# A change to a kernel

A Trainium2 kernel in Tile. Each change is traced through the code before it is run; then its result is given, and at the end why.

## The inputs

From the reference program:

~~~python
kernel_name = 'mk_flamingo_gated_d4_seqx_r4_ef3dc3'
~~~

The reference program's inputs, by name, type and shape:

~~~text
x: float32 [8, 256, 256]
ctx_1024: float32 [8, 256, 256]
mask_1x1xSxS2_bk1: bool [1, 1, 256, 256]
mask_BxS2_bf0: bool [8, 256]
g_xattn: float32 [4]
g_ffn: float32 [4]
L0_xattn_Wq: float32 [256, 256]
L0_xattn_Wk: float32 [256, 256]
L0_xattn_Wv: float32 [256, 256]
L0_xattn_Wo: float32 [256, 256]
L0_ffn_Wr: float32 [256, 8]
L0_ffn_br: float32 [8]
L0_ffn_W_up: float32 [4, 256, 682]
L0_ffn_b_up: float32 [4, 682]
L0_ffn_W_down: float32 [8, 682, 256]
L0_ffn_b_down: float32 [8, 256]
L1_xattn_Wq_w: float32 [256, 256]
L1_xattn_Wq_b: float32 [256]
L1_xattn_Wk_w: float32 [256, 256]
L1_xattn_Wk_b: float32 [256]
L1_xattn_Wv_w: float32 [256, 256]
L1_xattn_Wv_b: float32 [256]
L1_xattn_Wo_w: float32 [256, 256]
L1_xattn_Wo_b: float32 [256]
L1_ffn_rhs: float32 [256, 256]
L2_xattn_wq: float32 [256, 256]
L2_xattn_bq: float32 [256]
L2_xattn_wk: float32 [256, 256]
L2_xattn_bk: float32 [256]
L2_xattn_wv: float32 [256, 256]
L2_xattn_bv: float32 [256]
L2_xattn_wo: float32 [256, 256]
L2_xattn_bo: float32 [256]
L2_ffn_w1_w: float32 [1024, 256]
L2_ffn_w1_s: float32 [1024]
L2_ffn_w2_w: float32 [1024, 256]
L2_ffn_w2_s: float32 [1024]
L2_ffn_h1_w: float32 [1024, 1024]
L2_ffn_h1_s: float32 [1024]
L2_ffn_h2_w: float32 [1024, 1024]
L2_ffn_h2_s: float32 [1024]
L2_ffn_w3_w: float32 [256, 1024]
L2_ffn_w3_s: float32 [256]
L3_xattn_Wq: float32 [256, 256]
L3_xattn_bq: float32 [256]
L3_xattn_Wkv: float32 [256, 512]
L3_xattn_bkv: float32 [512]
L3_xattn_Wo: float32 [256, 256]
L3_xattn_bo: float32 [256]
L3_ffn_router_w: float32 [8, 256]
L3_ffn_w1: float32 [8, 256, 1024]
L3_ffn_w2: float32 [8, 1024, 256]
~~~

## The kernel

This version passes the check below. Parts that the changes do not touch are left out, as marked.

~~~python
from contextlib import ExitStack
import numpy as np
import concourse.bass as bass
import concourse.tile as tile
from concourse import mybir
from concourse.masks import make_identity
from concourse._compat import with_exitstack
F32 = mybir.dt.float32
BF16 = mybir.dt.bfloat16
I32 = mybir.dt.int32
U8 = mybir.dt.uint8
AF = mybir.ActivationFunctionType
ALU = mybir.AluOpType
AX = mybir.AxisListType
PSUM = bass.MemoryType.PSUM
P = 128
B, S, D = 8, 256, 256
N = B * S
NT = N // P
H, DK = 16, 16
HP = 32
NG = 4
E = 8
F0 = 682
F0C = [(c * P, min(P, F0 - c * P)) for c in range((F0 + P - 1) // P)]
TOPK0 = N // E
HID = 1024
CAP3 = int(1.25 * N / E * 2)
R_KEYMASK = DK
R_MAX = DK + 1
BIG = -1.0e30
RND = 12582912.0
@with_exitstack
def flamingo_kernel(ctx: ExitStack, tc: tile.TileContext, a: dict, out: bass.AP):
    nc = tc.nc
    const = ctx.enter_context(tc.tile_pool(name="const", bufs=1))
    xp = ctx.enter_context(tc.tile_pool(name="x", bufs=1))
    wp = ctx.enter_context(tc.tile_pool(name="w_attn", bufs=1))
    fw = ctx.enter_context(tc.tile_pool(name="w_ffn", bufs=2))
    lp = ctx.enter_context(tc.tile_pool(name="ln", bufs=2))
    ps_s = ctx.enter_context(tc.tile_pool(name="ps_s", bufs=2, space=PSUM))
    ps_m = ctx.enter_context(tc.tile_pool(name="ps_m", bufs=2, space=PSUM))
    ps_o = ctx.enter_context(tc.tile_pool(name="ps_o", bufs=2, space=PSUM))
    def psum_s(name):
        return ps_s.tile([P, 2, 2, 256], F32, tag="s", name=name)
    def psum_m(name):
        return ps_m.tile([P, 512], F32, tag="m", name=name)
    def psum_o(name):
        return ps_o.tile([P, 512], F32, tag="o", name=name)
    x_t = []
    for i in range(NT):
        t = xp.tile([P, D], F32, tag=f"x{i}", name=f"x{i}")
        nc.sync.dma_start(out=t, in_=a["x"][i * P : (i + 1) * P, :])
        x_t.append(t)
    ident = const.tile([P, P], F32, tag="ident", name="ident")
    make_identity(nc, ident)
    ident_b = const.tile([P, P], BF16, tag="ident_b", name="ident_b")
    nc.vector.tensor_copy(ident_b, ident)
    ones_b = const.tile([P, P], BF16, tag="ones_b", name="ones_b")
    nc.vector.memset(ones_b, 1.0)
    ones_f = const.tile([P, P], F32, tag="ones_f", name="ones_f")
    nc.vector.memset(ones_f, 1.0)
    tri_b = const.tile([P, P], BF16, tag="tri_b", name="tri_b")
    nc.gpsimd.affine_select(
        out=tri_b, in_=ones_b, compare_op=ALU.is_gt, fill=0.0, base=0,
        pattern=[[1, P]], channel_multiplier=-1,
    )
    desc = const.tile([P, E], F32, tag="desc", name="desc")
    nc.gpsimd.iota(desc, pattern=[[-1, E]], base=E, channel_multiplier=0, allow_small_or_imprecise_dtypes=True)
    tg = const.tile([P, 8], F32, tag="tg", name="tg")
    nc.scalar.dma_start(out=tg, in_=a["gates"].partition_broadcast(P))
    nc.scalar.activation(tg, tg, AF.Tanh)
    lnT = [xp.tile([P, 2, 512], F32, tag=f"lnT{i}", name=f"lnT{i}") for i in range(4)]
    def load_attn(l):
        w = {}
        for n, rows, cols in (("wq", 2, NG * P), ("wk", 2, NG * P), ("wv", 2, D), ("wo", NG, D)):
            w[n] = wp.tile([P, rows, cols], F32, tag=n, name=f"{n}{l}")
            nc.sync.dma_start(out=w[n], in_=a[f"{n}{l}"].rearrange("(c p) n -> p c n", p=P))
        for n in ("qb", "kb"):
            w[n] = wp.tile([P, NG], F32, tag=n, name=f"{n}{l}")
            nc.sync.dma_start(out=w[n], in_=a[f"{n}{l}"])
        if l > 0:
            for n in ("vb", "ob"):
                w[n] = wp.tile([1, D], F32, tag=n, name=f"{n}{l}")
                nc.sync.dma_start(out=w[n], in_=a[f"{n}{l}"])
        return w
    w_att = load_attn(0)
    ctxT = []
    for b in range(B):
        t = xp.tile([P, 2, S], F32, tag=f"ctxT{b}", name=f"ctxT{b}")
        nc.scalar.dma_start(
            out=t, in_=a["ctxT"][:, b * S : (b + 1) * S].rearrange("(c p) n -> p c n", p=P)
        )
        ctxT.append(t)
    mb0, mb0T = [const.tile([P, 2, 256], BF16, tag=n, name=n) for n in ("mb0", "mb0T")]
    nan0 = const.tile([P, S], F32, tag="nan0", name="nan0")
    for dst, n in ((mb0, "mask0"), (mb0T, "mask0T")):
        u = lp.tile([P, 2, 256], U8, tag="mask_u8", name=f"{n}_u8")
        nc.scalar.dma_start(out=u, in_=a[n].rearrange("(t p) k -> p t k", p=P))
        if n == "mask0T":
            m01 = lp.tile([P, 2, 256], BF16, tag="mask_b", name="mask_b", bufs=1)
            nc.vector.tensor_copy(m01, u)
            ps = psum_m("masked0")[:, 0:S]
            for kt in range(2):
                nc.tensor.matmul(ps, ones_b, m01[:, kt, :], start=(kt == 0), stop=(kt == 1))
            nc.vector.tensor_scalar(nan0, ps, float(S), None, ALU.is_lt)
        nc.vector.tensor_scalar(dst, u, BIG, None, ALU.mult)
    nc.vector.reciprocal(nan0, nan0)
    nc.vector.tensor_scalar(nan0, nan0, 0.0, None, ALU.mult)
    u2 = const.tile([P, B, S], U8, tag="mask2_u8", name="mask2_u8")
    nc.scalar.dma_start(out=u2, in_=a["mask2"].partition_broadcast(P))
    nan2 = const.tile([P, B], F32, tag="nan2", name="nan2")
    nc.vector.tensor_reduce(nan2, u2, axis=AX.X, op=ALU.min)
    nc.vector.tensor_scalar(nan2, nan2, -1.0, 1.0, ALU.mult, ALU.add)
    nc.vector.reciprocal(nan2, nan2)
    nc.vector.tensor_scalar(nan2, nan2, 0.0, None, ALU.mult)
    emask = const.tile([1, P], BF16, tag="emask", name="emask")
    nc.vector.memset(emask, 0.0)
    nc.vector.memset(emask.rearrange("p (j r) -> p j r", r=HP)[:, :, R_KEYMASK], 1.0)
    sel = const.tile([P, 4, HP], F32, tag="sel", name="sel")
    nc.vector.tensor_copy(
        sel,
        ident.rearrange("p (j r) -> p j r", r=HP)[:, :, DK : DK + 1].to_broadcast([P, 4, HP]),
    )
    nms = [const.tile([P, 2, NG, P], F32, tag=f"nm{k}", name=f"nm{k}") for k in range(2)]
    for nm in nms:
        nc.gpsimd.memset(nm, 0.0)
    def layernorm(n, each=None):
        mv = lp.tile([P, NT, 2], F32, tag="ln_mv", name=f"mv{n}")
        for i in range(NT):
            st = lp.tile([P, 6], F32, tag="ln_st", name=f"st{n}_{i}", bufs=4)
            nc.vector.bn_stats(st, x_t[i])
            nc.vector.bn_aggr(mv[:, i, :], st)
        rs = lp.tile([P, NT], F32, tag="ln_rs", name=f"rs{n}")
        nc.vector.tensor_scalar(rs, mv[:, :, 1], 1e-5, None, ALU.add)
        nc.scalar.activation(rs, rs, AF.Sqrt)
        nc.vector.reciprocal(rs, rs)
        for b in range(B):
            if each is None:
                ps = psum_m(f"lnps{n}_{b}").rearrange("p (c t n) -> p c t n", c=2, t=2)
            for t in range(2):
                i = 2 * b + t
                xn = lp.tile([P, D], F32, tag="xn", name=f"xn{n}_{i}", bufs=3)
                nc.vector.tensor_scalar(
                    xn, x_t[i], mv[:, i, 0:1], rs[:, i : i + 1], ALU.subtract, ALU.mult
                )
                if each is not None:
                    each(i, xn)
                    continue
                for c in range(2):
                    nc.tensor.transpose(ps[:, c, t, :], xn[:, c * P : (c + 1) * P], ident)
            if each is None:
                nc.scalar.copy(
                    lnT[b // 2][:, :, (b % 2) * S : (b % 2 + 1) * S],
                    ps.rearrange("p c t n -> p c (t n)"),
                )
    @with_exitstack
    def attention(ctx, l, mode, w):
        ap2 = ctx.enter_context(tc.tile_pool(name=f"attn{l}", bufs=2))
        sm = ctx.enter_context(tc.tile_pool(name=f"attn_small{l}", bufs=2))
        if mode == "head":
            sp = ctx.enter_context(tc.tile_pool(name=f"scores{l}", bufs=6))
        else:
            ep = ctx.enter_context(tc.tile_pool(name=f"exps{l}", bufs=2))
        Vs = [ap2.tile([P, 2, H, HP], F32, tag=f"V{k}", bufs=1, name=f"V{l}_{k}") for k in range(2)]
        for V in Vs:
            nc.gpsimd.memset(V[:, :, :, DK:], 0.0)
            if mode == "key":
                nc.gpsimd.memset(V[:, :, :, DK : DK + 1], 1.0)
        def project(b):
            xb = lnT[b // 2][:, :, (b % 2) * S : (b % 2 + 1) * S]
            qT = ap2.tile([P, NG, S], F32, tag="qT", name=f"qT{l}_{b}")
            kT = ap2.tile([P, NG, S], F32, tag="kT", name=f"kT{l}_{b}")
            V = Vs[b % 2]
            masked = l == 2
            if masked:
                mrow = sm.tile([1, S], BF16, tag="mrow", name=f"mrow{b}")
                nc.vector.tensor_scalar(mrow, u2[0:1, b, :], BIG, None, ALU.mult)
            for g in range(NG):
                ps = psum_m(f"qk{l}_{b}_{g}")
                for c in range(2):
                    nc.tensor.matmul(
# ... lines 183 to 185 left out
                for c in range(2):
                    nc.tensor.matmul(
                        ps[:, S:], w["wk"][:, c, g * P : (g + 1) * P], ctxT[b][:, c, :],
                        start=(c == 0), stop=(c == 1 and not masked),
                    )
                if masked:
                    nc.tensor.matmul(
                        ps[:, S:], emask, mrow, start=False, stop=True
                    )
                nc.scalar.activation(qT[:, g, :], ps[:, 0:S], AF.Identity, bias=w["qb"][:, g : g + 1])
                nc.vector.tensor_scalar(kT[:, g, :], ps[:, S:], w["kb"][:, g : g + 1], None, ALU.add)
            ps = psum_m(f"v{l}_{b}").rearrange("p (t n) -> p t n", t=2)
            for t in range(2):
# ... lines 199 to 207 left out
        def units():
            return [(g, jp) for g in range(NG) for jp in range(2)]
# ... lines 210 to 234 left out
        def put_maxima(b, qT):
            nm = nms[b % 2]
            for gp in range(2):
                ps = psum_m(f"nmT{l}_{b}_{gp}")
                for k in range(4):
                    nc.tensor.transpose(
                        ps[:, k * P : (k + 1) * P], nm[:, k % 2, 2 * gp + k // 2, :], ident
                    )
                q2 = qT[:, 2 * gp : 2 * gp + 2, :].rearrange("p g n -> p (g n)")
                nc.vector.tensor_tensor(q2, q2, ps, ALU.add)
        def scores(b, g, jp, qT, kT, rows):
            ps = psum_s(f"sc{l}_{b}_{g}_{jp}")
            masked = mode == "key" and l == 0
# ... lines 248 to 262 left out
            return ps
        def weighted(po, g, heads, v_of, e_of, cols=slice(0, S)):
            for kt in range(2):
                for j in heads:
                    nc.tensor.matmul(
                        po[j * HP : (j + 1) * HP, g % 2, cols], v_of(j, kt), e_of(j, kt),
                        start=(kt == 0), stop=(kt == 1),
                    )
        def psum_av(b, gp):
            return psum_o(f"av{l}_{b}_{gp}").rearrange("p (g n) -> p g n", g=2)
        def finish(b, oT):
            po = psum_m(f"po{l}_{b}").rearrange("p (t n) -> p t n", t=2)
            for t in range(2):
                for g in range(NG):
                    nc.tensor.matmul(
                        po[:, t, :], oT[:, g, t * P : (t + 1) * P], w["wo"][:, g, :],
                        start=(g == 0), stop=(g == NG - 1 and l == 0),
                    )
                if l > 0:
                    nc.tensor.matmul(po[:, t, :], ones_f[0:1, :], w["ob"], start=False, stop=True)
                xi = x_t[2 * b + t]
                nc.vector.scalar_tensor_tensor(xi, po[:, t, :], tg[:, l : l + 1], xi, ALU.mult, ALU.add)
        def out_tile(b):
            return ap2.tile([P, NG, S], F32, tag="oT", name=f"oT{l}_{b}")
        def key_first(b):
            qT, kT, V = project(b)
            maxima(b, qT, kT)
            return qT, kT, V
        def key_second(b, qT, kT, V):
# ... lines 292 to 294 left out
            def second(g, jp, e):
# ... lines 296 to 302 left out
                if g % 2 == 1 and jp == 1:
# ... lines 304 to 307 left out
                    r = sm.tile([P, 2 * S], F32, tag="rden", name=f"rden{l}_{b}_{g}")
# ... lines 309 to 318 left out
            for g, jp in units():
                ps = scores(b, g, jp, qT, kT, R_MAX + 1)
                e = ep.tile([P, 2, 2, 256], F32, tag="e", name=f"e{l}_{b}_{g}_{jp}")
# ... lines 322 to 327 left out
        def head_first(b):
            qT, kT, V = project(b)
            sc = {
                (qh, kt): sp.tile([P, H, P], F32, tag="sc", name=f"sc{l}_{b}_{qh}_{kt}")
# ... lines 332 to 340 left out
            for (qh, kt), s in sc.items():
                m = sm.tile([P, P], F32, tag="hm", name=f"hm{l}_{b}_{qh}_{kt}")
# ... lines 343 to 345 left out
                z = sm.tile([P, P], F32, tag="hz", name=f"hz{l}_{b}_{qh}_{kt}")
# ... lines 347 to 364 left out
        def query_first(b):
            return project(b)
        def query_second(b, qT, kT, V):
            oT = out_tile(b)
            po = {}
            def second(g, jp, e, v):
                if g % 2 == 0 and jp == 0:
                    po[0] = psum_av(b, g // 2)
                weighted(
                    po[0], g, (2 * jp, 2 * jp + 1),
                    lambda j, kt: v[:, j % 2, kt, :],
                    lambda j, kt: e[:, j % 2, kt, :],
                )
                if g % 2 == 1 and jp == 1:
                    nc.scalar.copy(oT[:, g - 1 : g + 1, :], po[0])
            last = None
            for g, jp in units():
                ps = scores(b, g, jp, qT, kT, DK)
                h = 4 * g + 2 * jp
                e = ep.tile([P, 2, 2, 256], F32, tag="e", name=f"e{l}_{b}_{g}_{jp}")
                m = sm.tile([P, 2, 2], F32, tag="qm", name=f"qm{l}_{b}_{g}_{jp}")
                z = sm.tile([P, 2, 2], F32, tag="qz", name=f"qz{l}_{b}_{g}_{jp}")
                v = sm.tile([P, 2, 2, HP], F32, tag="qv", name=f"qv{l}_{b}_{g}_{jp}")
# ... lines 388 to 405 left out
        first, second_ = {
            "key": (key_first, key_second),
            "head": (head_first, head_second),
            "query": (query_first, query_second),
        }[mode]
# ... lines 411 to 415 left out
    sm = rt = big = None
    def open_ffn(stack, l):
        nonlocal sm, rt, big
        sm = stack.enter_context(tc.tile_pool(name=f"ffn_small{l}", bufs=2))
        rt = stack.enter_context(tc.tile_pool(name=f"route{l}", bufs=1))
        big = stack.enter_context(tc.tile_pool(name=f"hidden{l}", bufs=2))
    def router(l, w_name, b_name):
        wr = sm.tile([P, 2, E], F32, tag="wr", name=f"wr{l}")
        nc.sync.dma_start(out=wr, in_=a[w_name].rearrange("(c p) e -> p c e", p=P))
        ps = psum_m(f"lg{l}")[:, 0 : NT * E].rearrange("p (t e) -> p t e", e=E)
        for i in range(NT):
            for c in range(2):
                nc.tensor.matmul(
                    ps[:, i, :], lnT[i // 4][:, c, (i % 4) * P : (i % 4 + 1) * P], wr[:, c, :],
                    start=(c == 0), stop=(c == 1),
                )
        pr = rt.tile([P, NT, E], F32, tag="pr", name=f"pr{l}")
        if b_name is not None:
            br = sm.tile([P, E], F32, tag="br", name=f"br{l}")
            nc.sync.dma_start(out=br, in_=a[b_name].partition_broadcast(P))
            nc.vector.tensor_tensor(pr, ps, br.unsqueeze(1).to_broadcast([P, NT, E]), ALU.add)
        else:
            nc.vector.tensor_copy(pr, ps)
        m = rt.tile([P, NT], F32, tag="rm", name=f"rm{l}")
        nc.vector.tensor_reduce(m, pr, axis=AX.X, op=ALU.max)
        nc.vector.tensor_tensor(pr, pr, bc_e(m), ALU.subtract)
        nc.scalar.activation(pr, pr, AF.Exp)
        nc.vector.tensor_reduce(m, pr, axis=AX.X, op=ALU.add)
        nc.vector.reciprocal(m, m)
        nc.vector.tensor_tensor(pr, pr, bc_e(m), ALU.mult)
        return pr
    def bc_e(m):
        return m.unsqueeze(2).to_broadcast([P, NT, E])
    def bc_t(m):
        return m.unsqueeze(1).to_broadcast([P, NT, E])
    def counts_before(name, oh):
        cum = rt.tile([P, NT, E], BF16, tag="cum", name=f"cum{name}")
        nc.vector.memset(cum[:, 0, :], 0.0)
        for i in range(1, NT):
            nc.vector.tensor_tensor(cum[:, i, :], cum[:, i - 1, :], oh[:, i - 1, :], ALU.add)
        ps = psum_m(f"before{name}")[:, 0 : NT * E]
        nc.tensor.matmul(ps, tri_b, oh.rearrange("p t e -> p (t e)"), start=True, stop=False)
        nc.tensor.matmul(ps, ones_b, cum.rearrange("p t e -> p (t e)"), start=False, stop=True)
        return ps.rearrange("p (t e) -> p t e", e=E)
    def count_all(name, oh):
        c = rt.tile([P, E], BF16, tag="cnt", name=f"cnt{name}", bufs=2)
        with nc.allow_low_precision(reason="counts up to 16 are exact"):
            nc.vector.tensor_reduce(c, oh.rearrange("p t e -> p e t"), axis=AX.X, op=ALU.add)
        ps = psum_m(f"count{name}")[:, 0:E]
        nc.tensor.matmul(ps, ones_b, c, start=True, stop=True)
        return ps
    @with_exitstack
    def ffn0(ctx, l):
        open_ffn(ctx, 0)
        pr = router(0, "Wr0", "br0")
        th = rt.tile([P, E], I32, tag="th", name="th")
        nc.vector.memset(th, 0)
        for bit in range(29, -1, -1):
            cand = rt.tile([P, E], I32, tag="cand", name=f"cand{bit}", bufs=2)
            nc.vector.tensor_scalar(cand, th, 1 << bit, None, ALU.bitwise_or)
            ge = rt.tile([P, NT, E], BF16, tag="ge", name=f"ge{bit}", bufs=2)
            nc.vector.tensor_tensor(ge, pr, bc_t(cand.bitcast(F32)), ALU.is_ge)
            ps = count_all(f"_{bit}", ge)
            take = rt.tile([P, E], I32, tag="take", name=f"take{bit}", bufs=2)
            nc.vector.tensor_scalar(take, ps, float(TOPK0), float(1 << bit), ALU.is_ge, ALU.mult)
            nc.vector.tensor_tensor(th, th, take, ALU.bitwise_or)
        thf = th.bitcast(F32)
        sel = rt.tile([P, NT, E], BF16, tag="ge", name="sel", bufs=2)
        eq = rt.tile([P, NT, E], BF16, tag="eq", name="eq")
        nc.vector.tensor_tensor(sel, pr, bc_t(thf), ALU.is_gt)
        nc.vector.tensor_tensor(eq, pr, bc_t(thf), ALU.is_equal)
        ps = count_all("_gt", sel)
        need = rt.tile([P, E], F32, tag="need", name="need")
        nc.vector.tensor_scalar(need, ps, -1.0, float(TOPK0), ALU.mult, ALU.add)
        rank = counts_before("_eq", eq)
        gate = rt.tile([P, NT, E], F32, tag="gate", name="gate0")
        nc.vector.tensor_tensor(gate, rank, bc_t(need), ALU.is_lt)
        nc.vector.tensor_tensor(gate, gate, eq, ALU.mult)
        nc.vector.tensor_tensor(gate, gate, sel, ALU.add)
        nc.vector.tensor_tensor(gate, gate, pr, ALU.mult)
        nc.vector.tensor_scalar(gate, gate, tg[:, 4:5], None, ALU.mult)
        bd = sm.tile([E, D], F32, tag="bd", name="bd")
        nc.sync.dma_start(out=bd, in_=a["bd0"])
        for q in range(4):
            ps = psum_m(f"gT{q}")
            gT = sm.tile([E, 512], F32, tag="gT", name=f"gT{q}", bufs=1)
            for k in range(4):
                nc.tensor.transpose(ps[0:E, k * P : (k + 1) * P], gate[:, 4 * q + k, :], ident)
            nc.scalar.copy(gT, ps[0:E, :])
            for k in range(4):
                po = psum_o(f"gb{q}_{k}")[:, 0:D]
                nc.tensor.matmul(po, gT[:, k * P : (k + 1) * P], bd, start=True, stop=True)
                xi = x_t[4 * q + k]
                nc.vector.tensor_tensor(xi, xi, po, ALU.add)
        bu = sm.tile([P, 4, len(F0C)], F32, tag="bu", name="bu")
        nc.sync.dma_start(out=bu, in_=a["bu0"])
        def up(g, hf, wu):
            mid = big.tile([P, len(F0C), 1024], F32, tag="big", name=f"mid{g}_{hf}")
            for fc, (f0, fn) in enumerate(F0C):
                ps = psum_s(f"up{g}_{hf}_{fc}").rearrange("p a b n -> p a (b n)")
                for tb in range(2):
                    for c in range(2):
                        nc.tensor.matmul(
                            ps[:fn, tb, :], wu[:, c, f0 : f0 + fn], lnT[2 * hf + tb][:, c, :],
                            start=(c == 0), stop=(c == 1),
                        )
                nc.scalar.activation(
                    mid[:fn, fc, :], ps[:fn].rearrange("p a n -> p (a n)"), AF.Silu,
                    bias=bu[:fn, g, fc : fc + 1],
                )
            return mid
        def down(g, hf, mid, wd):
            for k in range(8):
                i = 8 * hf + k
                po = psum_o(f"dn{g}_{i}").rearrange("p (e n) -> p e n", e=2)
                for e in range(2):
                    for fc, (f0, fn) in enumerate(F0C):
                        nc.tensor.matmul(
                            po[:, e, :], mid[:fn, fc, k * P : (k + 1) * P], wd[e][:fn, fc, :],
                            start=(fc == 0), stop=(fc == len(F0C) - 1),
                        )
                for e in range(2):
                    nc.vector.scalar_tensor_tensor(
                        x_t[i], po[:, e, :], gate[:, i, 2 * g + e : 2 * g + e + 1], x_t[i],
                        ALU.mult, ALU.add,
                    )
        last = None
        for g in range(4):
            wu = fw.tile([P, 2, F0], F32, tag="wa", name=f"wu{g}")
            nc.sync.dma_start(out=wu, in_=a["wu0"][g].rearrange("(c p) f -> p c f", p=P))
            wd = []
            for e in range(2):
                t = fw.tile([P, len(F0C), D], F32, tag="wb", bufs=3, name=f"wd{g}_{e}")
# ... lines 549 to 559 left out
    def quantise(name, dst, src, scale_out):
        nc.vector.tensor_reduce(scale_out, src, axis=AX.X, op=ALU.max, apply_absolute_value=True)
        nc.vector.tensor_scalar(scale_out, scale_out, 1e-12, 1.0 / 127.0, ALU.max, ALU.mult)
        r = sm.tile([P, 1], F32, tag="qr", name=f"qr{name}", bufs=4)
        nc.vector.reciprocal(r, scale_out)
        t = sm.tile([P, D], F32, tag="qt", name=f"qt{name}")
        nc.vector.tensor_scalar(t, src, r, RND, ALU.mult, ALU.add)
        nc.vector.tensor_scalar(t, t, RND, 127.0, ALU.subtract, ALU.min)
        nc.vector.tensor_scalar(dst, t, -127.0, None, ALU.max)
    @with_exitstack
    def ffn1(ctx, n):
        open_ffn(ctx, 1)
        rT = sm.tile([P, 2, D], F32, tag="rT", name="rT", bufs=1)
        nc.sync.dma_start(out=rT, in_=a["rhs1T"].rearrange("(c p) n -> p c n", p=P))
        rq = sm.tile([P, 2, D], BF16, tag="rq", name="rq", bufs=1)
        rsc = sm.tile([P, 2], F32, tag="rsc", name="rsc", bufs=1)
        for c in range(2):
            quantise(f"r{c}", rq[:, c, :], rT[:, c, :], rsc[:, c : c + 1])
        rqT = sm.tile([P, 2, D], BF16, tag="rqT", name="rqT", bufs=1)
        for c in range(2):
            ps = ps_m.tile([P, 2, P], BF16, tag="m", name=f"rqT{c}")
# ... lines 581 to 583 left out
        sb = sm.tile([P, D], F32, tag="sb", name="sb1", bufs=1)
        ps = psum_m("sb1")[:, 0:D]
        for c in range(2):
            dg = sm.tile([P, P], F32, tag="dg", name=f"dg{c}")
# ... lines 588 to 590 left out
        def each(i, xn):
            xq = sm.tile([P, D], BF16, tag="xq", name=f"xq{i}")
            sc = sm.tile([P, 1], F32, tag="xsc", name=f"xsc{i}", bufs=4)
            quantise(f"x{i}", xq, xn, sc)
            ps = ps_m.tile([P, 2, P], BF16, tag="m", name=f"xqT{i}")
            for c in range(2):
                nc.tensor.transpose(ps[:, c, :], xq[:, c * P : (c + 1) * P], ident_b)
            xqT = sm.tile([P, 2, P], BF16, tag="xqT", name=f"xqTs{i}")
            nc.scalar.copy(xqT, ps)
            po = psum_o(f"f1_{i}")[:, 0:D]
            for c in range(2):
                nc.tensor.matmul(po, xqT[:, c, :], rqT[:, c, :], start=(c == 0), stop=(c == 1))
            t = sm.tile([P, D], F32, tag="qo", name=f"qo{i}")
            nc.vector.scalar_tensor_tensor(t, po, sc, sb, ALU.mult, ALU.mult)
            nc.gpsimd.tensor_tensor(x_t[i], x_t[i], t, ALU.add)
        layernorm(n, each)
    @with_exitstack
    def ffn2(ctx, l):
        open_ffn(ctx, 2)
        scl = sm.tile([P, 4, 8], F32, tag="scl", name="scl", bufs=1)
        nc.sync.dma_start(out=scl, in_=a["s2"])
        s3 = sm.tile([P, D], F32, tag="sb", name="s3", bufs=1)
        nc.sync.dma_start(out=s3, in_=a["s2_3"].partition_broadcast(P))
        nc.vector.tensor_scalar(s3, s3, tg[:, 6:7], None, ALU.mult)
        w3 = fw.tile([P, 8, D], F32, tag="wb", bufs=3, name="w3")
        nc.sync.dma_start(out=w3, in_=a["w3_2T"].rearrange("(c p) n -> p c n", p=P))
        def product(name, wt, cols, kc, rhs):
            ps = psum_s(name).rearrange("p a b n -> p a (b n)")
            for tb in range(2):
                for c in range(kc):
                    nc.tensor.matmul(
                        ps[:, tb, :], wt[:, c, cols * P : (cols + 1) * P], rhs(c, tb),
                        start=(c == 0), stop=(c == kc - 1),
                    )
            return ps.rearrange("p a n -> p (a n)")
        for hf in range(2):
            hs = big.tile([P, 8, 1024], F32, tag="big", name=f"h0_{hf}")
            ln = lambda c, tb: lnT[2 * hf + tb][:, c, :]
            w1 = fw.tile([P, 2, HID], F32, tag="wa", name=f"w1_{hf}")
            nc.sync.dma_start(out=w1, in_=a["w1_2T"].rearrange("(c p) n -> p c n", p=P))
            w2 = fw.tile([P, 2, HID], F32, tag="wb", bufs=3, name=f"w2_{hf}")
            nc.sync.dma_start(out=w2, in_=a["w2_2T"].rearrange("(c p) n -> p c n", p=P))
            for fc in range(8):
                p1 = product(f"w1_{hf}_{fc}", w1, fc, 2, ln)
                nc.scalar.activation(hs[:, fc, :], p1, AF.Silu, scale=scl[:, 0, fc : fc + 1])
                p2 = product(f"w2_{hf}_{fc}", w2, fc, 2, ln)
                nc.vector.scalar_tensor_tensor(
                    hs[:, fc, :], p2, scl[:, 1, fc : fc + 1], hs[:, fc, :], ALU.mult, ALU.mult
                )
            for k, wn in ((2, "h1_2T"), (3, "h2_2T")):
                hd = big.tile([P, 8, 1024], F32, tag="big", name=f"{wn}_{hf}")
                for q in range(4):
                    wt = fw.tile([P, 8, 256], F32, tag="wa", name=f"{wn}_{hf}_{q}")
                    nc.sync.dma_start(
                        out=wt, in_=a[wn][:, q * 256 : (q + 1) * 256].rearrange("(c p) n -> p c n", p=P)
                    )
                    for f in range(2):
                        fc = 2 * q + f
                        src = hs
                        ps = product(
                            f"{wn}p_{hf}_{fc}", wt, f, 8,
                            lambda c, tb: src[:, c, tb * 512 : (tb + 1) * 512],
                        )
                        nc.scalar.activation(hd[:, fc, :], ps, AF.Gelu, scale=scl[:, k, fc : fc + 1])
                hs = hd
            for k in range(8):
                i = 8 * hf + k
                po = psum_o(f"w3_{i}")[:, 0:D]
                for c in range(8):
                    nc.tensor.matmul(
                        po, hs[:, c, k * P : (k + 1) * P], w3[:, c, :], start=(c == 0), stop=(c == 7)
                    )
                t = sm.tile([P, D], F32, tag="qo", name=f"f2o{i}")
                nc.vector.tensor_tensor(t, po, s3, ALU.mult)
                nc.gpsimd.tensor_tensor(x_t[i], x_t[i], t, ALU.add)
    @with_exitstack
    def ffn3(ctx, l):
        open_ffn(ctx, 3)
        pr = router(3, "Wr3T", None)
        oh, top = [], []
        for k in range(2):
            m = rt.tile([P, NT], F32, tag=f"top{k}", name=f"top{k}")
            nc.vector.tensor_reduce(m, pr, axis=AX.X, op=ALU.max)
            f = rt.tile([P, NT, E], F32, tag="first", name=f"first{k}")
            nc.vector.tensor_tensor(f, pr, bc_e(m), ALU.is_equal)
            nc.vector.tensor_tensor(f, f, bc_t(desc), ALU.mult)
            fm = rt.tile([P, NT], F32, tag="fm", name=f"fm{k}")
            nc.vector.tensor_reduce(fm, f, axis=AX.X, op=ALU.max)
            o = rt.tile([P, NT, E], BF16, tag=f"oh{k}", name=f"oh{k}")
            nc.vector.tensor_tensor(o, f, bc_e(fm), ALU.is_equal)
            if k == 0:
                nc.vector.scalar_tensor_tensor(pr, o, -2.0, pr, ALU.mult, ALU.add)
            oh.append(o)
            top.append(m)
        den = rt.tile([P, NT], F32, tag="fm", name="den")
        nc.vector.tensor_tensor(den, top[0], top[1], ALU.add)
        nc.vector.reciprocal(den, den)
        nc.vector.tensor_scalar(den, den, tg[:, 7:8], None, ALU.mult)
        gate = rt.tile([P, NT, E], F32, tag="gate", name="gate3")
        for k in range(2):
            g = gate if k == 0 else rt.tile([P, NT, E], F32, tag="first", name="gk")
            nc.vector.tensor_tensor(top[k], top[k], den, ALU.mult)
            pos = counts_before(f"_k{k}", oh[k])
            nc.vector.tensor_scalar(g, pos, float(CAP3), None, ALU.is_lt)
            nc.vector.tensor_tensor(g, g, oh[k], ALU.mult)
            nc.vector.tensor_tensor(g, g, bc_e(top[k]), ALU.mult)
            if k == 1:
                nc.vector.tensor_tensor(gate, gate, g, ALU.add)
        def up(e, hf, w1):
            h = big.tile([P, 8, 1024], F32, tag="big", name=f"h3_{e}_{hf}")
            for fc in range(8):
                ps = psum_s(f"u3_{e}_{hf}_{fc}").rearrange("p a b n -> p a (b n)")
                for tb in range(2):
                    for c in range(2):
                        nc.tensor.matmul(
                            ps[:, tb, :], w1[:, c, fc * P : (fc + 1) * P], lnT[2 * hf + tb][:, c, :],
                            start=(c == 0), stop=(c == 1),
                        )
                nc.scalar.activation(h[:, fc, :], ps.rearrange("p a n -> p (a n)"), AF.Gelu)
            return h
        def down(e, hf, h, w2):
            for k in range(8):
                i = 8 * hf + k
                po = psum_o(f"d3_{e}_{i}")[:, 0:D]
                for fc in range(8):
                    nc.tensor.matmul(
                        po, h[:, fc, k * P : (k + 1) * P], w2[:, fc, :], start=(fc == 0), stop=(fc == 7)
                    )
                nc.vector.scalar_tensor_tensor(
                    x_t[i], po, gate[:, i, e : e + 1], x_t[i], ALU.mult, ALU.add
                )
                if e == E - 1:
                    nc.sync.dma_start(out=out[i * P : (i + 1) * P, :], in_=x_t[i])
        last = None
        for e in range(E):
            w1 = fw.tile([P, 2, HID], F32, tag="wa", name=f"w1e{e}")
            nc.sync.dma_start(out=w1, in_=a["w1_3"][e].rearrange("(c p) n -> p c n", p=P))
            w2 = fw.tile([P, 8, D], F32, tag="wb", bufs=3, name=f"w2e{e}")
            nc.sync.dma_start(out=w2, in_=a["w2_3"][e].rearrange("(c p) n -> p c n", p=P))
            for hf in range(2):
                h = up(e, hf, w1)
                if last is not None:
                    down(*last)
                last = (e, hf, h, w2)
        down(*last)
    for l, mode in enumerate(("key", "head", "key", "query")):
        layernorm(2 * l)
        attention(l, mode, w_att)
        if l < 3:
            w_att = load_attn(l + 1)
        if l != 1:
            layernorm(2 * l + 1)
        (ffn0, ffn1, ffn2, ffn3)[l](2 * l + 1)
def _padded_heads(w):
    o = np.zeros((w.shape[0], H, HP), w.dtype)
    o[:, :, :DK] = w.reshape(-1, H, DK)
    return o.reshape(w.shape[0], H * HP)
def _padded_bias(b, one):
    o = np.zeros((H, HP), np.float32)
    if b is not None:
        o[:, :DK] = b.reshape(H, DK)
    o[:, one] = 1.0
    return o.reshape(NG, 4 * HP).T
def _layout(i):
    f = {k: np.asarray(v) for k, v in i.items()}
# ... lines 756 to 765 left out
    p = "L1_xattn_"
    attn.append(tuple(t for n in "qkvo" for t in (f[f"{p}W{n}_w"].T, f[f"{p}W{n}_b"])))
    p = "L2_xattn_"
    attn.append(tuple(t for n in "qkvo" for t in (f[f"{p}w{n}"].T, f[f"{p}b{n}"])))
    p = "L3_xattn_"
    wkv, bkv = f[p + "Wkv"], f[p + "bkv"]
    attn.append(
        (f[p + "Wq"], f[p + "bq"], wkv[:, :D], bkv[:D], wkv[:, D:], bkv[D:], f[p + "Wo"], f[p + "bo"])
    )
# ... lines 775 to 785 left out
    d["rhs1T"] = f["L1_ffn_rhs"].T
    for n in ("w1", "w2", "h1", "h2", "w3"):
        d[f"{n}_2T"] = f[f"L2_ffn_{n}_w"].T
    d["s2"] = np.stack(
# ... lines 790 to 795 left out
def kernel(**inputs):
# ... lines 797 to 800 left out
    for name, v in _layout(inputs).items():
        arrays[f"in_{name}_dram"] = v
        args[name] = nc.dram_tensor(
            f"in_{name}_dram", v.shape, mybir.dt.from_np(v.dtype), kind="ExternalInput"
        ).ap()
    out = nc.dram_tensor("out_dram", (N, D), F32, kind="ExternalOutput").ap()
# ... lines 807 to 811 left out
~~~

## The check

Each version is built for the chip and then run in the instruction-level simulator with its race detector on. The run must end, and the outputs must be finite and agree with the reference within bounds. A version can fail by a data race, a semaphore race, a deadlock, NaN or inf, wrong values, a read of memory that it has not written, or a refusal by the build. The simulator fills memory that was never written with NaN and refuses most reads of bytes that still belong to an earlier tile. Tile gives a tile its slot at its first write; tiles of one tag take their slots in the order in which the code first writes them, while other ready work may be reordered; a deadlock over slots is found when the kernel is built. The race detector takes semaphore waits and drains, with what follows from them, as order. Queue order serves between TensorE's matmuls and transposes, except in the row-tile case below; on another engine it does not order a compute instruction's write after an earlier compute instruction's read, whatever the distance. It also counts as data races, when nothing orders them, two engines on one PSUM bank and 32-partition quadrant, reads included; two matmuls from different row tiles of one tiling mode into one bank and quadrant; and two Pool instructions in which different Q7 cores both read or both write the same 16 partitions, the cores being counted from each operand's start partition. A wait on an engine's compute instruction covers its earlier compute instructions. Most reads of SBUF or PSUM bytes last written under another tensor's name are refused, padding included.

## Change 1, to the kernel above

~~~diff
--- before.py
+++ after.py
@@ -26,6 +26,7 @@
 TOPK0 = N // E
 HID = 1024
 CAP3 = int(1.25 * N / E * 2)
+B3 = (2 * N + E * 255) // 256
 R_KEYMASK = DK
 R_MAX = DK + 1
 BIG = -1.0e30
@@ -41,6 +42,7 @@
     ps_s = ctx.enter_context(tc.tile_pool(name="ps_s", bufs=2, space=PSUM))
     ps_m = ctx.enter_context(tc.tile_pool(name="ps_m", bufs=2, space=PSUM))
     ps_o = ctx.enter_context(tc.tile_pool(name="ps_o", bufs=2, space=PSUM))
+    dram = ctx.enter_context(tc.tile_pool(name="rows", bufs=1, space=bass.MemoryType.DRAM))
     def psum_s(name):
         return ps_s.tile([P, 2, 2, 256], F32, tag="s", name=name)
     def psum_m(name):
@@ -67,6 +69,10 @@
     )
     desc = const.tile([P, E], F32, tag="desc", name="desc")
     nc.gpsimd.iota(desc, pattern=[[-1, E]], base=E, channel_multiplier=0, allow_small_or_imprecise_dtypes=True)
+    part = const.tile([P, 1], I32, tag="part", name="part")
+    nc.gpsimd.iota(part, pattern=[[0, 1]], base=0, channel_multiplier=1)
+    iota_b = const.tile([P, P], BF16, tag="iota_b", name="iota_b")
+    nc.gpsimd.iota(iota_b, pattern=[[1, P]], base=0, channel_multiplier=0, allow_small_or_imprecise_dtypes=True)
     tg = const.tile([P, 8], F32, tag="tg", name="tg")
     nc.scalar.dma_start(out=tg, in_=a["gates"].partition_broadcast(P))
     nc.scalar.activation(tg, tg, AF.Tanh)
@@ -125,7 +131,7 @@
     nms = [const.tile([P, 2, NG, P], F32, tag=f"nm{k}", name=f"nm{k}") for k in range(2)]
     for nm in nms:
         nc.gpsimd.memset(nm, 0.0)
-    def layernorm(n, each=None):
+    def layernorm(n, each=None, rows=None):
         mv = lp.tile([P, NT, 2], F32, tag="ln_mv", name=f"mv{n}")
         for i in range(NT):
             st = lp.tile([P, 6], F32, tag="ln_st", name=f"st{n}_{i}", bufs=4)
@@ -147,6 +153,8 @@
                 if each is not None:
                     each(i, xn)
                     continue
+                if rows is not None:
+                    nc.sync.dma_start(out=rows[i * P : (i + 1) * P, :], in_=xn)
                 for c in range(2):
                     nc.tensor.transpose(ps[:, c, t, :], xn[:, c * P : (c + 1) * P], ident)
             if each is None:
@@ -464,6 +472,17 @@
         ps = psum_m(f"count{name}")[:, 0:E]
         nc.tensor.matmul(ps, ones_b, c, start=True, stop=True)
         return ps
+    def split3(name, src, shape):
+        parts = []
+        for k in range(3):
+            h = rt.tile(shape, BF16, tag=f"sp{k}", name=f"{name}{k}")
+            nc.vector.tensor_copy(h, src)
+            parts.append(h)
+            if k < 2:
+                d = rt.tile(shape, F32, tag="sp_rest", name=f"{name}r{k}", bufs=2)
+                nc.vector.tensor_tensor(d, src, h, ALU.subtract)
+                src = d
+        return parts
     @with_exitstack
     def ffn0(ctx, l):
         open_ffn(ctx, 0)
@@ -664,83 +683,205 @@
                 nc.vector.tensor_tensor(t, po, s3, ALU.mult)
                 nc.gpsimd.tensor_tensor(x_t[i], x_t[i], t, ALU.add)
     @with_exitstack
-    def ffn3(ctx, l):
+    def ffn3(ctx, l, rows):
         open_ffn(ctx, 3)
-        pr = router(3, "Wr3T", None)
-        oh, top = [], []
-        for k in range(2):
-            m = rt.tile([P, NT], F32, tag=f"top{k}", name=f"top{k}")
-            nc.vector.tensor_reduce(m, pr, axis=AX.X, op=ALU.max)
-            f = rt.tile([P, NT, E], F32, tag="first", name=f"first{k}")
-            nc.vector.tensor_tensor(f, pr, bc_e(m), ALU.is_equal)
-            nc.vector.tensor_tensor(f, f, bc_t(desc), ALU.mult)
-            fm = rt.tile([P, NT], F32, tag="fm", name=f"fm{k}")
-            nc.vector.tensor_reduce(fm, f, axis=AX.X, op=ALU.max)
-            o = rt.tile([P, NT, E], BF16, tag=f"oh{k}", name=f"oh{k}")
-            nc.vector.tensor_tensor(o, f, bc_e(fm), ALU.is_equal)
-            if k == 0:
-                nc.vector.scalar_tensor_tensor(pr, o, -2.0, pr, ALU.mult, ALU.add)
-            oh.append(o)
-            top.append(m)
-        den = rt.tile([P, NT], F32, tag="fm", name="den")
-        nc.vector.tensor_tensor(den, top[0], top[1], ALU.add)
-        nc.vector.reciprocal(den, den)
-        nc.vector.tensor_scalar(den, den, tg[:, 7:8], None, ALU.mult)
-        gate = rt.tile([P, NT, E], F32, tag="gate", name="gate3")
-        for k in range(2):
-            g = gate if k == 0 else rt.tile([P, NT, E], F32, tag="first", name="gk")
-            nc.vector.tensor_tensor(top[k], top[k], den, ALU.mult)
-            pos = counts_before(f"_k{k}", oh[k])
-            nc.vector.tensor_scalar(g, pos, float(CAP3), None, ALU.is_lt)
-            nc.vector.tensor_tensor(g, g, oh[k], ALU.mult)
-            nc.vector.tensor_tensor(g, g, bc_e(top[k]), ALU.mult)
-            if k == 1:
-                nc.vector.tensor_tensor(gate, gate, g, ALU.add)
-        def up(e, hf, w1):
-            h = big.tile([P, 8, 1024], F32, tag="big", name=f"h3_{e}_{hf}")
-            for fc in range(8):
-                ps = psum_s(f"u3_{e}_{hf}_{fc}").rearrange("p a b n -> p a (b n)")
-                for tb in range(2):
+        acc = dram.tile([N + P, D], F32, tag="acc3", name="acc3")
+        for i in range(NT):
+            nc.scalar.dma_start(out=acc[i * P : (i + 1) * P, :], in_=x_t[i])
+        HB = 2 * B3
+        with tc.tile_pool(name="pairs3", bufs=1) as pp:
+            tok_i = pp.tile([P, NT, 2], I32, tag="tok_i", name="tok1_i")
+            tok = pp.tile([P, NT, 2], BF16, tag="tok", name="tok1")
+            nc.gpsimd.iota(tok_i, pattern=[[P, NT], [0, 2]], base=1, channel_multiplier=1)
+            nc.vector.tensor_scalar(tok_i[:, :, 0], tok_i[:, :, 0], 4, None, ALU.logical_shift_right)
+            nc.vector.tensor_scalar(tok_i[:, :, 1], tok_i[:, :, 1], 15, None, ALU.bitwise_and)
+            nc.vector.tensor_copy(tok, tok_i)
+            iota_h = pp.tile([P, HB], F32, tag="iota_h", name="iota_h")
+            nc.gpsimd.iota(iota_h, pattern=[[1, HB]], base=0, channel_multiplier=0, allow_small_or_imprecise_dtypes=True)
+            pr = router(3, "Wr3T", None)
+            oh, top = [], []
+            for k in range(2):
+                m = rt.tile([P, NT], F32, tag=f"top{k}", name=f"top{k}")
+                nc.vector.tensor_reduce(m, pr, axis=AX.X, op=ALU.max)
+                f = rt.tile([P, NT, E], F32, tag="f3", name=f"first{k}")
+                nc.vector.tensor_tensor(f, pr, bc_e(m), ALU.is_equal)
+                nc.vector.tensor_tensor(f, f, bc_t(desc), ALU.mult)
+                fm = rt.tile([P, NT], F32, tag="fm", name=f"fm{k}")
+                nc.vector.tensor_reduce(fm, f, axis=AX.X, op=ALU.max)
+                o = rt.tile([P, NT, E], BF16, tag=f"oh{k}", name=f"oh{k}")
+                nc.vector.tensor_tensor(o, f, bc_e(fm), ALU.is_equal)
+                if k == 0:
+                    nc.vector.scalar_tensor_tensor(pr, o, -2.0, pr, ALU.mult, ALU.add)
+                oh.append(o)
+                top.append(m)
+            den = rt.tile([P, NT], F32, tag="den", name="den")
+            nc.vector.tensor_tensor(den, top[0], top[1], ALU.add)
+            nc.vector.reciprocal(den, den)
+            nc.vector.tensor_scalar(den, den, tg[:, 7:8], None, ALU.mult)
+            n_k = rt.tile([P, 2, E], F32, tag="n_k", name="n_k")
+            for k in range(2):
+                nc.vector.tensor_copy(n_k[:, k, :], count_all(f"_k{k}", oh[k]))
+            nb_i = rt.tile([P, E], I32, tag="nb_i", name="nb_i")
+            nc.vector.scalar_tensor_tensor(nb_i, n_k[:, 0, :], 255.0, n_k[:, 1, :], ALU.add, ALU.add)
+            nc.vector.tensor_scalar(nb_i, nb_i, 8, None, ALU.logical_shift_right)
+            nb = rt.tile([P, E], F32, tag="nb", name="nb")
+            nc.vector.tensor_copy(nb, nb_i)
+            end = rt.tile([P, E], F32, tag="end", name="end")
+            nc.vector.tensor_copy(end, nb)
+            for e in range(1, E):
+                nc.vector.tensor_tensor(end[:, e : e + 1], end[:, e : e + 1], end[:, e - 1 : e], ALU.add)
+            ended = pp.tile([1, B3, E], F32, tag="ended", name="ended")
+            nc.vector.tensor_tensor(
+                ended, end[0:1].unsqueeze(1).to_broadcast([1, B3, E]),
+                iota_h[0:1, 0:B3].unsqueeze(2).to_broadcast([1, B3, E]), ALU.is_le,
+            )
+            be = rt.tile([1, B3], F32, tag="be", name="be")
+            nc.vector.tensor_reduce(be, ended, axis=AX.X, op=ALU.add)
+            be_i = rt.tile([1, B3], I32, tag="be_i", name="be_i")
+            nc.vector.tensor_scalar(be_i, be, float(E - 1), None, ALU.min)
+            base = rt.tile([P, 2, E], F32, tag="base", name="base")
+            nc.vector.tensor_tensor(base[:, 0, :], end, nb, ALU.subtract)
+            nc.vector.tensor_scalar(base[:, 0, :], base[:, 0, :], 256.0, None, ALU.mult)
+            nc.vector.tensor_tensor(base[:, 1, :], base[:, 0, :], n_k[:, 0, :], ALU.add)
+            slot = rt.tile([P, 2, NT], F32, tag="slot", name="slot")
+            gate = rt.tile([P, 2, NT], F32, tag="gate", name="gate3")
+            for k in range(2):
+                pos = counts_before(f"_k{k}", oh[k])
+                w = rt.tile([P, NT, E], F32, tag="f3", name=f"pos{k}")
+                nc.vector.tensor_tensor(w, pos, oh[k], ALU.mult)
+                nc.vector.tensor_reduce(slot[:, k, :], w, axis=AX.X, op=ALU.add)
+                g = gate[:, k, :]
+                nc.vector.tensor_scalar(g, slot[:, k, :], float(CAP3), None, ALU.is_lt)
+                nc.vector.tensor_tensor(g, g, top[k], ALU.mult)
+                nc.vector.tensor_tensor(g, g, den, ALU.mult)
+                w = rt.tile([P, NT, E], F32, tag="f3", name=f"base{k}")
+                nc.vector.tensor_tensor(w, bc_t(base[:, k, :]), oh[k], ALU.mult)
+                b = rt.tile([P, NT], F32, tag="fm", name=f"b{k}")
+                nc.vector.tensor_reduce(b, w, axis=AX.X, op=ALU.add)
+                nc.vector.tensor_tensor(slot[:, k, :], slot[:, k, :], b, ALU.add)
+            slot_i = rt.tile([P, 2 * NT], I32, tag="slot_i", name="slot_i")
+            nc.vector.tensor_copy(slot_i, slot.rearrange("p k t -> p (k t)"))
+            hb_i = rt.tile([P, 2 * NT], I32, tag="hb_i", name="hb_i")
+            nc.vector.tensor_scalar(hb_i, slot_i, 7, None, ALU.logical_shift_right)
+            nc.vector.tensor_scalar(slot_i, slot_i, P - 1, None, ALU.bitwise_and)
+            hb, place = [rt.tile([P, 2 * NT], F32, tag=n, name=n) for n in ("hb", "place")]
+            nc.vector.tensor_copy(hb, hb_i)
+            nc.vector.tensor_copy(place, slot_i)
+            SH = [P, 2 * NT, HB]
+            inb = pp.tile(SH, BF16, tag="inb", name="inb")
+            nc.vector.tensor_tensor(
+                inb, iota_h.unsqueeze(1).to_broadcast(SH), hb.unsqueeze(2).to_broadcast(SH), ALU.is_equal
+            )
+            vals = pp.tile([P, 2 * NT, 5, HB], BF16, tag="vals", name="vals3")
+            parts = split3("g3", gate.rearrange("p k t -> p (k t)"), [P, 2 * NT])
+            for v in range(2):
+                for k in range(2):
+                    h = slice(k * NT, (k + 1) * NT)
+                    nc.gpsimd.tensor_tensor(
+                        vals[:, h, v, :], inb[:, h, :], tok[:, :, v : v + 1].to_broadcast([P, NT, HB]), ALU.mult
+                    )
+            for v in range(3):
+                nc.vector.tensor_tensor(
+                    vals[:, :, 2 + v, :], inb, parts[v].unsqueeze(2).to_broadcast(SH), ALU.mult
+                )
+            ps = psum_o("lists3")[:, 0 : 5 * HB]
+            for j in range(2 * NT):
+                at = rt.tile([P, P], BF16, tag="at", name=f"at{j}", bufs=4)
+                nc.vector.tensor_scalar(at, iota_b, place[:, j : j + 1], None, ALU.is_equal)
+                nc.tensor.matmul(
+                    ps, at, vals[:, j].rearrange("p v h -> p (v h)"), start=(j == 0), stop=(j == 2 * NT - 1)
+                )
+            lists = rt.tile([P, 5, HB], F32, tag="lists", name="lists3")
+            nc.vector.tensor_copy(lists.rearrange("p v h -> p (v h)"), ps)
+        num = rt.tile([P, HB], F32, tag="num", name="num")
+        nc.vector.scalar_tensor_tensor(num, lists[:, 0, :], 16.0, lists[:, 1, :], ALU.mult, ALU.add)
+        nc.vector.tensor_scalar(num, num, 1.0, None, ALU.subtract)
+        src = rt.tile([P, HB], I32, tag="src", name="src3")
+        nc.vector.tensor_scalar(src, num, 0.0, None, ALU.max)
+        spare = rt.tile([P, 1], F32, tag="spare", name="spare")
+        nc.vector.tensor_scalar(spare, part, float(N + 1), None, ALU.add)
+        empty = rt.tile([P, HB], F32, tag="empty", name="empty")
+        nc.vector.tensor_scalar(empty, num, 0.0, spare, ALU.is_lt, ALU.mult)
+        dst = rt.tile([P, HB], I32, tag="dst", name="dst3")
+        nc.vector.tensor_tensor(dst, num, empty, ALU.add)
+        sg = rt.tile([P, HB], F32, tag="sg", name="sg3")
+        nc.vector.tensor_tensor(sg, lists[:, 2, :], lists[:, 3, :], ALU.add)
+        nc.vector.tensor_tensor(sg, sg, lists[:, 4, :], ALU.add)
+        def fetch(j):
+            e = nc.values_load(be_i[0:1, j : j + 1], engines=[mybir.EngineType.SP], min_val=0, max_val=E - 1)
+            w1 = fw.tile([P, 2, HID], F32, tag="wa", name=f"w1b{j}")
+            nc.sync.dma_start(
+                out=w1, in_=a["w1_3"][bass.ds(e, 1)].rearrange("o (c p) n -> p (o c) n", p=P)
+            )
+            w2 = fw.tile([P, 8, D], F32, tag="wb", bufs=3, name=f"w2b{j}")
+            nc.sync.dma_start(
+                out=w2, in_=a["w2_3"][bass.ds(e, 1)].rearrange("o (c p) n -> p (o c) n", p=P)
+            )
+            return w1, w2
+        def gather(j):
+            gT = big.tile([P, 2, 256], F32, tag="gT", name=f"g3T{j}")
+            for k in range(2):
+                s = 2 * j + k
+                xg = sm.tile([P, D], F32, tag="xg", name=f"x3g{s}", bufs=4)
+                nc.gpsimd.indirect_dma_start(
+                    out=xg, out_offset=None, in_=rows[:, :],
+                    in_offset=bass.IndirectOffsetOnAxis(ap=src[:, s : s + 1], axis=0),
+                )
+                ps = psum_m(f"g3Tp{s}")[:, 0:D].rearrange("p (c n) -> p c n", c=2)
+                for c in range(2):
+                    nc.tensor.transpose(ps[:, c, :], xg[:, c * P : (c + 1) * P], ident)
+                nc.vector.tensor_copy(gT[:, :, k * P : (k + 1) * P], ps)
+            return gT
+        def up(j, gT, w1):
+            h = big.tile([P, 8, 256], F32, tag="h3", name=f"h3_{j}")
+            for q in range(2):
+                ps = psum_s(f"u3_{j}_{q}").rearrange("p a b n -> p (a b) n")
+                for f in range(4):
+                    fc = 4 * q + f
                     for c in range(2):
                         nc.tensor.matmul(
-                            ps[:, tb, :], w1[:, c, fc * P : (fc + 1) * P], lnT[2 * hf + tb][:, c, :],
-                            start=(c == 0), stop=(c == 1),
+                            ps[:, f, :], w1[:, c, fc * P : (fc + 1) * P], gT[:, c, :], start=(c == 0), stop=(c == 1)
                         )
-                nc.scalar.activation(h[:, fc, :], ps.rearrange("p a n -> p (a n)"), AF.Gelu)
+                nc.scalar.activation(h[:, 4 * q : 4 * q + 4, :], ps, AF.Gelu)
             return h
-        def down(e, hf, h, w2):
-            for k in range(8):
-                i = 8 * hf + k
-                po = psum_o(f"d3_{e}_{i}")[:, 0:D]
+        def down(j, h, w2):
+            for k in range(2):
+                s = 2 * j + k
+                po = psum_o(f"d3_{s}")[:, 0:D]
                 for fc in range(8):
                     nc.tensor.matmul(
                         po, h[:, fc, k * P : (k + 1) * P], w2[:, fc, :], start=(fc == 0), stop=(fc == 7)
                     )
-                nc.vector.scalar_tensor_tensor(
-                    x_t[i], po, gate[:, i, e : e + 1], x_t[i], ALU.mult, ALU.add
-                )
-                if e == E - 1:
-                    nc.sync.dma_start(out=out[i * P : (i + 1) * P, :], in_=x_t[i])
+                y = sm.tile([P, D], F32, tag="y", name=f"y3_{s}", bufs=4)
+                nc.vector.tensor_scalar(y, po, sg[:, s : s + 1], None, ALU.mult)
+                nc.gpsimd.indirect_dma_start(
+                    out=acc[:, :], out_offset=bass.IndirectOffsetOnAxis(ap=dst[:, s : s + 1], axis=0),
+                    in_=y, in_offset=None, compute_op=ALU.add,
+                )
         last = None
-        for e in range(E):
-            w1 = fw.tile([P, 2, HID], F32, tag="wa", name=f"w1e{e}")
-            nc.sync.dma_start(out=w1, in_=a["w1_3"][e].rearrange("(c p) n -> p c n", p=P))
-            w2 = fw.tile([P, 8, D], F32, tag="wb", bufs=3, name=f"w2e{e}")
-            nc.sync.dma_start(out=w2, in_=a["w2_3"][e].rearrange("(c p) n -> p c n", p=P))
-            for hf in range(2):
-                h = up(e, hf, w1)
-                if last is not None:
-                    down(*last)
-                last = (e, hf, h, w2)
+        for j in range(B3):
+            w1, w2 = fetch(j)
+            h = up(j, gather(j), w1)
+            if last is not None:
+                down(*last)
+            last = (j, h, w2)
         down(*last)
+        for q in range(4):
+            (nc.sync, nc.scalar)[q % 2].dma_start(
+                out=out[q * 512 : (q + 1) * 512, :], in_=acc[q * 512 : (q + 1) * 512, :]
+            )
+    rows3 = dram.tile([N, D], F32, tag="rows3", name="rows3")
     for l, mode in enumerate(("key", "head", "key", "query")):
         layernorm(2 * l)
         attention(l, mode, w_att)
         if l < 3:
             w_att = load_attn(l + 1)
         if l != 1:
-            layernorm(2 * l + 1)
-        (ffn0, ffn1, ffn2, ffn3)[l](2 * l + 1)
+            layernorm(2 * l + 1, rows=rows3 if l == 3 else None)
+        if l == 3:
+            ffn3(7, rows3)
+        else:
+            (ffn0, ffn1, ffn2)[l](2 * l + 1)
 def _padded_heads(w):
     o = np.zeros((w.shape[0], H, HP), w.dtype)
     o[:, :, :DK] = w.reshape(-1, H, DK)
~~~

### Trace

1. The diff in order.
 - `B3` is added. A DRAM pool `rows` is added. Constants `part` (I32) and `iota_b` (BF16) are written by Pool iota.
 - `layernorm` gains `rows`: one sync DMA per `xn` (tag `xn`, bufs 3) into DRAM.
 - `split3` is added, with tags `sp0..2` and `sp_rest` (bufs 2).
 - `ffn3` is rewritten. DRAM tile `acc` has N+P rows. Pool `pairs3` holds `tok_i`, `tok`, `iota_h`, `ended`, `inb`, `vals`. Routing moves to slots, and one accumulation group in an `o` bank builds the lists.
 - `fetch` loads weights by register, `gather` uses indirect reads, `up` and `down` work on 256 pairs, and an accumulating scatter goes into `acc`. `acc` is copied to `out`.
 - The caller creates `rows3` and passes it for l = 3.

2. Block count. (4096 + 8·255)//256 = 6136//256 = 23, so HB = 46. Each expert needs floor((n+255)/256) blocks, and these sum to at most 23. `nb_i` adds 255 and both counts, then shifts by 8, which matches. The highest slot is below 23·256 = 5888 = 46·128, so no slot falls outside the lists.

3. Expert of a block. `ended` is `end <= j`. With nb = 2, 3, ..., end = 2, 5, ...: j = 0 gives 0, j = 2 gives 1. Past the final end the count is 8, and `min` with 7 bounds it. `be_i` is in `rt`, so closing `pairs3` does not remove it before `values_load`. The `max_val=E - 1` bound holds.

4. Slots. `base[:,0]` is (end − nb)·256, and `base[:,1]` adds n_0. `counts_before` gives an exclusive rank. First and second choices of one expert therefore occupy disjoint ranges. CAP3 is 640, compared with the rank before `base` is added, as the old code did. Over-capacity pairs keep a slot with gate 0. The slot integers are exact in fp32.

5. Reused tags. `f3` is taken by first0, first1, pos0, base0, pos1, base1; each is reduced before the next is first written. `fm` is taken by fm0, fm1, b0, b1 in the same way. `den` now has its own tag. `sp_rest` holds two remainders in two slots, and `d` is created while the previous remainder is still read, at k = 1. No slot cycle appears.

6. Token numbers. `tok_i` is 1 + p + 128t, up to 2048. The high part is at most 128 and the low part at most 15, both exact in BF16. A filled slot yields 16·hi + lo − 1, which is its row. An empty slot yields −1. The gate is split into three BF16 parts, enough for fp32 accuracy. Pool writes the v = 0 and 1 strips of `vals` and VectorE writes 2 to 4, so the bytes are disjoint. The Pool operands are all in SBUF and start at partition 0.

7. PSUM. The lists matmul writes 5·46 = 230 fp32 columns of 512, start only at j = 0 and stop at j = 31, in its own bank. Does `up` break a partial sum? Each bank holds two 256-column groups. Group f = 0 finishes both c matmuls before f = 1 starts, and the Trainium skill's PSUM page says a first matmul clears bits and not data. The finished columns keep their values. Pools total 4 + 2 + 2 banks, unchanged.

8. Space. `big` tiles of 32 KiB twice are replaced here by gT (2 KiB) and h3 (8 KiB), twice each. `vals` is 32·5·46·2 = 14720 bytes and `inb` 2944. The level-3 total shrinks.

9. Gather. `rows3` rows i·128 to i·128+127 are written for i = 0 to 15, hence all 2048 rows. `src` is max(num, 0), so empty slots read row 0, in bounds. `xg` is wholly written before the transpose. `fetch` DMAs take `ds(e,1)` with (o c) of size 2 and 8, matching `w1` and `w2`. The h3 and `w2` tiles pass from trip j to `down` of j at trip j+1; for j = 22 the last `down` closes it. `wb` with 3 slots covers this, and `wa` with 2 covers `w1`.

10. Duplicates in the scatter. The skill's DMA page says a repeated destination in one accumulating scatter loses addends. One half-block belongs to one expert. A token names an expert once, because `pr` gets −2 after the first choice and `desc` breaks ties. Empty slots give −1 + (N + 1 + p) = N + p, distinct per partition. Within one DMA all rows are unique.

11. Order between scatters. The same page asks for a semaphore wait between accumulates on the same bytes. Every scatter names all of `acc[:, :]`, a tile, so each depends on the previous one and on the 16 initial stores. The final copies read `acc` and depend on the last scatter. No unordered pair remains.

12. Who writes rows N to N+127 of `acc` before the first scatter touches them? The only initial writes are `acc[i * P : (i + 1) * P, :], in_=x_t[i]` for i = 0..15, rows 0 to 2047. The tile has 2176 rows. No memset or DMA covers 2048 to 2175.

13. Are those rows actually reached? There are 5888 slots and 4096 pairs, so 1792 slots are empty on every input. Each sends y = po·0 to row N + p with `compute_op=ALU.add`. The skill states that the accumulate reads its destination and writes it later. The read of row N + p thus takes bytes never written, filled with NaN. The final copy reads rows 0 to 2047 only, so that NaN would not reach `out`.

14. Legality. Shifts and ANDs act on I32 tiles, pointer scalars are F32, and an accumulating DMA is issued from Pool, which the skill requires. `lists`, `num`, `dst` and `sg` are written in full before they are read.

15. Weighing. Routing, slots, banks and ordering hold. The remaining fault is certain on every schedule: the accumulating scatter reads spare rows of `acc` that nothing wrote. It stays off the output, so a pass remains possible if the simulator does not test the destination read of an accumulating DMA. By the stated check, a read of unwritten memory is the expected first failure.

Verdict before the run: it reads memory that it has not written, or goes out of bounds (chance of passing: 46 in 100).

### Result

The version passed the check. It also gave the right result on a Trainium2 chip.

## Why change 1 passed

A near version deadlocked:

~~~text
DeadlockException: Deadlock detected!
Tile b0_12067 (needed by I-12068, InstTensorReduce from kernel.py::760) is waiting for a slot of tag 'fm' of pool 'route3' (bufs=1); all of that tag's slots are held by den_11998.
Tile pos1_12090 (needed by I-12091, InstTensorTensor from kernel.py::751) is waiting for a slot of tag 'f3' of pool 'route3' (bufs=1); all of that tag's slots are held by base0_12065.
Tile w1b2_12386 (needed by I-12387, InstDMACopy from kernel.py::813) is waiting for a slot of tag 'wa' of pool 'w_ffn' (bufs=2); all of that tag's slots are held by w1b0_12254, w1b1_12306.
[cut]
~~~

From that version to this one:

~~~diff
--- before.py
+++ after.py
@@ -715,5 +715,5 @@
                 oh.append(o)
                 top.append(m)
-            den = rt.tile([P, NT], F32, tag="fm", name="den")
+            den = rt.tile([P, NT], F32, tag="den", name="den")
             nc.vector.tensor_tensor(den, top[0], top[1], ALU.add)
             nc.vector.reciprocal(den, den)
~~~

The easiest place to break was the single slot of tag `fm` in `rt`, whose pool has `bufs=1`. `den` is written before the `for k in range(2):` loop and is last read by `nc.vector.tensor_tensor(g, g, den, ALU.mult)` at k = 1. Between those points, k = 0 first writes `b0`, also tagged `fm`.

In the near version `b0` therefore waits for `den`. `den` is freed only after the k = 1 gate product, which needs `slot[:, 1, :]`, which is reduced from `pos1`. `pos1` needs the one `f3` slot, held by `base0`, and the reader of `base0` is the reduce into `b0`. The message names exactly these waits: `b0_12067` on `den_11998`, and `pos1_12090` on `base0_12065`. The `w1b2_12386` wait is likely a consequence, since no block can finish.

`tag="den"` gives `den` its own slot. `fm0`, `fm1`, `b0` and `b1` then each have their last read before the next first write, so the cycle is gone. The rule comes from the message and the stated slot behaviour. The old kernel could put `den` in `fm` because no `fm` tile followed it.

The trace in hindsight. Step 15 went wrong in its forecast. Steps 12 and 13 hold: the only initial stores are `acc[i * P : (i + 1) * P, :]` for rows 0 to 2047, and 1792 empty slots add into rows 2048 to 2175. The passing version has this access. Step 15 assumed that the destination read of an accumulating DMA on never-written DRAM is itself refused.

The check, as stated, fills such memory with NaN and refuses most reads of bytes that still belong to an earlier tile; `acc3` and `rows3` have separate tags with one tile each. The NaN stays in spare rows, and `out=out[q * 512 : (q + 1) * 512, :]` copies only rows 0 to 2047, as step 13 itself noted. Gathers read `rows`, never `acc`. The check also lists a read of unwritten memory as a failure, but the pass shows that this read, whose value reaches no output, did not count as one.

Step 5 saw that `den` has its own tag but never followed its lifetime across `b0`, so it missed what that line prevents.

To carry over. When a one-slot tag gains a later tile inside a loop, check that the holder's last read, over all trips, comes before that tile's first write. For spare F32 scatter rows in DRAM never initialised, follow whether anything but the accumulating scatter reads them before forecasting a failure.
